# A change to a kernel

A Trainium2 kernel in raw Bass. Each change is traced through the code before it is run; then its result is given, and at the end why.

## The inputs

The reference program's inputs, by name, type and shape:

~~~text
x: float32 [3125, 256]
src: int32 [50000]
dst: int32 [50000]
L0_gnn_W: float32 [256, 256]
L0_gnn_att_src: float32 [8, 32]
L0_gnn_att_dst: float32 [8, 32]
L0_gnn_bias: float32 [256]
L0_gnn_gamma: float32 [256]
L0_gnn_beta: float32 [256]
L0_ffn_router_w: float32 [8, 256]
L0_ffn_w1: float32 [8, 682, 256]
L0_ffn_w2: float32 [8, 256, 682]
L0_ffn_w3: float32 [8, 682, 256]
L1_gnn_W: float32 [256, 256]
L1_gnn_b: float32 [256]
L1_ffn_W_fx: float32 [256, 512]
L1_ffn_b_fx: float32 [512]
L1_ffn_W_x: float32 [256, 512]
L1_ffn_b_x: float32 [512]
L1_ffn_W_slice: float32 [64, 64]
L1_ffn_b_slice: float32 [64]
L1_ffn_W_q: float32 [64, 64]
L1_ffn_W_k: float32 [64, 64]
L1_ffn_W_v: float32 [64, 64]
L1_ffn_W_out: float32 [512, 256]
L1_ffn_b_out: float32 [256]
L1_ffn_temperature: float32 [1, 8, 1, 1]
~~~

## The kernel

This version passes the check below. Parts that the changes do not touch are left out, as marked.

~~~python
from contextlib import ExitStack
import numpy as np
import concourse.bass as bass
from concourse import mybir
F32 = mybir.dt.float32
F32R = mybir.dt.float32r
I32 = mybir.dt.int32
U32 = mybir.dt.uint32
ALU = mybir.AluOpType
ACT = mybir.ActivationFunctionType
AX = mybir.AxisListType.X
N, C, E = 3125, 256, 50000
P, NT = 125, 25
TB = 5
H, D = 8, 32
EP = 128
ET = 392
SB = 14
# ... lines 19 to 26 left out
class Steps:
    def __init__(self, sem):
        self.sem, self.n, self.turn = sem, 0, None
    def __call__(self, eng, ins):
        ins.then_inc(self.sem, 1)
        self.n += 1
        eng.wait_ge(self.sem, self.n if self.turn is None else self.turn * self.k + self.n)
    def loop(self, turn, k):
        self.turn, self.k, self.first = turn, k, self.n
    def end(self, turns):
        assert self.n - self.first == self.k, (self.n - self.first, self.k)
        self.n, self.turn = self.first + self.k * turns, None
class Kernel:
# ... lines 40 to 43 left out
    def sb(self, name, shape, dt=F32, ctx=None):
        return (ctx or self.ctx).enter_context(self.nc.sbuf_tensor(name, shape, dt))
    def sem(self, name):
        s = self.nc.semaphore(name)
        if self.opened is None:
            return self.ctx.enter_context(s)
        self.opened.append(self.layer.enter_context(s))
        return self.opened[-1]
    def gather_sem(self, name):
        return self.ctx.enter_context(self.nc.semaphore(name))
# ... lines 54 to 63 left out
    def dram(self, name, shape, dt=F32):
        return self.nc.dram_tensor(name, shape, dt, kind=SCRATCH).ap()
SCRATCH = "Internal"
def setup(k):
    k.ps = [k.ctx.enter_context(k.nc.psum_tensor(f"bank{i}", [128, 512], F32)) for i in range(8)]
    k.ident = k.sb("ident", [128, 128])
    k.ones = k.sb("ones", [128, 128])
    k.res = k.sb("res", [P, NT, C])
# ... lines 72 to 74 left out
    k.node = k.sb("node", [P, NT])
    k.deg = k.sb("deg", [P, NT])
    k.main_row = k.sb("main_row", [P, NT], I32)
    k.chain_row = k.sb("chain_row", [P, NT], I32)
    k.start_row = k.sb("start_row", [P, NT], I32)
    k.src_e = k.sb("src_e", [EP, ET], I32)
# ... lines 81 to 83 left out
    k.joins = k.sb("joins", [128, ET])
    k.cont_q = k.sb("cont_q", [Q, J * EP])
    k.tile_dst = k.sb("tile_dst", [Q, J], I32)
    k.xh_tab = k.dram("xh_tab", [N, XW])
    k.adst_tab = k.dram("adst_tab", [N, H])
    k.adst_edge = k.dram("adst_edge", [ET * EP, H])
    k.gate = k.sb("gate", [P, 2, NT])
# ... lines 91 to 97 stand in the diff
    k.chains = k.dram("chains", [ET + 1, RW])
def tile_of(a, t):
    return a[:, bass.ds(t, 1), :].rearrange("p a c -> p (a c)")
def first_phase(k):
    nc, st = k.nc, k.steps
    ctx = ExitStack()
    with ctx:
        sb = lambda n, s, d=F32: k.sb(n, s, d, ctx)
        srcq_i, dstq_i = sb("srcq_i", [Q, J * EP], I32), sb("dstq_i", [Q, J * EP], I32)
# ... lines 107 to 111 left out
        before = sb("before", [P, NT])
        tile = sb("tile", [P, NT])
        tile_i = sb("tile_i", [P, NT], I32)
        window = sb("window", [P, NT, EP])
        start, end, last = sb("start", [P, NT]), sb("end", [P, NT]), sb("last", [P, NT])
        last_i, has, t0, t1 = sb("last_i", [P, NT], I32), sb("has", [P, NT]), sb("t0", [P, NT]), sb("t1", [P, NT])
# ... lines 118 to 125 left out
        mark = sb("mark", [1, 1])
# ... lines 127 to 133 left out
        x_in = k.sem("x_in")
# ... lines 135 to 141 left out
        windows_in = k.gather_sem("windows_in")
# ... lines 143 to 149 left out
        def _(sp):
# ... lines 151 to 160 left out
            sp.dma_start(k.start_tab[0:N].rearrange("(p t) -> p t", p=P), start[:, :]).then_inc(starts_out, 16)
            sp.dma_start(k.start_tab[N:N + 1].rearrange("(a b) -> a b", a=1), total[:, :]).then_inc(starts_out, 16)
            sp.wait_ge(starts_out, 32)
            sp.dma_start(end[:, :], k.start_tab[1:N + 1].rearrange("(p t) -> p t", p=P)).then_inc(ends_in, 16)
# ... lines 165 to 167 left out
        def _(act):
            act.dma_start(w[:, :, 0:C], k.a["L0_gnn_W"].rearrange("(a p) c -> p a c", p=128)).then_inc(w_in, 16)
            for i, name in enumerate(("L0_gnn_att_src", "L0_gnn_att_dst")):
                act.dma_start(att[:, i, :], k.a[name].rearrange("(a h) d -> a (h d)", a=1).to_broadcast([128, C])).then_inc(att_in, 16)
            act.dma_start(k.res[:, :, :], k.a["x"].rearrange("(p t) c -> p t c", p=P)).then_inc(x_in, 16)
            norm_roots(k, act, deviations, roots)
            act.sem_inc(xt_made, TB)
            with act.Fori(0, NT // TB) as i:
# ... lines 176 to 183 left out
        def _(pool):
            me = st["pool"]
            nc.gpsimd.memset(srcq_i[:, :], 0).then_inc(padded, 1)
            nc.gpsimd.memset(dstq_i[:, :], N).then_inc(padded, 1)
# ... lines 188 to 196 left out
            for t in range(NT):
                pool.indirect_dma_start(out=window[:, t, :], out_offset=None, in_=k.dst_pad.rearrange("(a b) -> a b", b=EP),
                                        in_offset=bass.IndirectOffsetOnAxis(ap=tile_i[:, t:t + 1], axis=0)).then_inc(windows_in, 16)
        @block.tensor
        def _(pe):
# ... lines 202 to 209 left out
            nc.tensor.matmul(k.ps[4][:, 0:ET], k.ident[:, 0:1].to_broadcast([128, 128]), k.dst_e[:, :], start=True, stop=True).then_inc(turned, 1)
            nc.tensor.matmul(k.ps[5][:, 0:ET], k.ident[:, EP - 1:EP].to_broadcast([128, 128]), k.dst_e[:, :], start=True, stop=True).then_inc(turned, 1)
            pe.sem_inc(xt_turned, TB)
            pe.sem_inc(projected, TB)
# ... lines 214 to 230 left out
        def _(dve):
# ... lines 232 to 242 left out
            for b, t in enumerate((k.dst_e, k.src_e, k.fwd_e, k.bwd_e)):
# ... lines 244 to 246 left out
                if b == 0:
                    dve.sem_inc(ends_b, 1)
# ... lines 249 to 251 left out
            dve.sem_inc(banks_read, 1)
# ... lines 253 to 261 left out
            dve.sem_inc(taken, TB)
# ... lines 263 to 267 left out
            dve.sem_inc(w_ready, 1)
            dve.wait_ge(x_in, 16)
            norm_stats(k, dve, deviations, roots)
            def norm_body(i):
                for s in range(TB):
# ... lines 273 to 276 left out
                    v.tensor_tensor(tile_of(k.res, t), tile_of(k.res, t), xn[:, s, :], ALU.add).then_inc(xn_made, 1)
# ... lines 278 to 322 left out
    v, me = k.nc.vector, k.steps["dve"]
# ... lines 324 to 337 left out
def spread_phase(k):
    nc, st = k.nc, k.steps
    ctx = ExitStack()
    with ctx:
        sb = lambda n, s, d=F32: k.sb(n, s, d, ctx)
# ... lines 343 to 345 left out
        firsts_in = k.gather_sem("firsts_in")
        starts_out, sparse_in = k.gather_sem("node_starts_out"), k.sem("sparse_in")
# ... lines 348 to 355 left out
        def _(pool):
            for t in range(NT):
                pool.indirect_dma_start(out=k.adst_edge, out_offset=bass.IndirectOffsetOnAxis(ap=k.start_row[:, t:t + 1], axis=0),
                                        in_=k.xh[:, t, XW:RW], in_offset=None, bounds_check=NO_ROW - 1, oob_is_err=False).then_inc(starts_out, 16)
            for j in range(J):
                pool.indirect_dma_start(out=firsts[:, j, :], out_offset=None, in_=k.adst_tab,
                                        in_offset=bass.IndirectOffsetOnAxis(ap=k.tile_dst[:, j:j + 1], axis=0)).then_inc(firsts_in, 16)
            for t in range(SB):
                pool.indirect_dma_start(out=k.slots[0][0][:, t, :], out_offset=None, in_=k.xh_tab,
                                        in_offset=bass.IndirectOffsetOnAxis(ap=k.src_e[:, t:t + 1], axis=0)).then_inc(k.slots[0][1], 16)
# ... lines 366 to 387 left out
R = 4
def rows_slots(k, name, width, slots, ctx):
    return [(k.sb(f"{name}_rows{s}", [EP, SB, width], F32, ctx), k.gather_sem(f"{name}_rows_in{s}")) for s in slots]
def edge_phase(k, name, table, weighted, here):
# ... lines 392 to 396 left out
    rows, rows_in = zip(*k.slots)
    with ctx:
        sb = lambda n, s, d=F32: k.sb(f"{name}_{n}", s, d, ctx)
        sem = lambda n: k.sem(f"{name}_{n}")
        ix = [sb(f"ix{s}", [EP, SB], I32) for s in range(R)]
# ... lines 402 to 410 left out
        ix_made, issuing = sem("ix_made"), sem("issuing")
# ... lines 412 to 418 left out
        def _(sp):
            out_rows = k.parts[0:ET * EP, 0:out_w].rearrange("(b t e) c -> e b t c", t=SB, e=EP)
            dst_rows = k.dst_pad.rearrange("(b e) -> b e", b=NB)
            sp.sem_inc(outs_free, 2)
            def load(b, s, guarded=True):
                if guarded:
                    sp.wait_ge(same_made, b)
                sp.dma_start(dstb[s][:, :], dst_rows[bass.ds(b, 1), :].to_broadcast([EP, SB * EP])).then_inc(dstb_in[s], 16)
            def store(b, s, turn):
# ... lines 428 to 430 left out
                sp.dma_start(out_rows[:, bass.ds(b, 1), :, :].rearrange("e b t c -> e (b t) c"), outs[s][:, :, :]).then_inc(outs_out[s], 16)
                sp.wait_ge(outs_out[s], 16 * turn + 16)
                sp.sem_inc(outs_free, 1)
# ... lines 434 to 443 left out
        def _(pool):
            def gather(b, s):
                pool.wait_ge(sums, b * SB + SB)
                nc.gpsimd.tensor_copy(ix[s][:, :], k.src_e[:, bass.ds(b * SB, SB)]).then_inc(ix_made, 1)
                pool.wait_ge(ix_made, b + 1 - here)
                pool.sem_inc(issuing, 1)
                for t in range(SB):
                    pool.indirect_dma_start(out=rows[s][:, t, :], out_offset=None, in_=table,
                                            in_offset=bass.IndirectOffsetOnAxis(ap=ix[s][:, t:t + 1], axis=0)).then_inc(rows_in[s], 16)
# ... lines 453 to 458 left out
        def _(dve):
            v, me = nc.vector, st["dve"]
            dve.sem_inc(same_made, 1)
            with dve.Fori(0, NB // R) as i:
                if weighted:
                    me.loop(i, 2 * R)
                for s in range(R):
# ... lines 466 to 468 left out
                    v.tensor_tensor(same[s % 2][:, :, :], dstb[s % 2][:, :].rearrange("p (t e) -> p t e", t=SB),
                                    k.dst_e[:, bass.ds(b * SB, SB)].rearrange("p (t a) -> p t a", a=1).to_broadcast([EP, SB, EP]),
                                    ALU.is_equal).then_inc(same_made, 1)
# ... lines 472 to 493 left out
        def _(pe):
            pe.sem_inc(sums, R * SB)
# ... lines 496 to 517 left out
        def _(act):
            act.sem_inc(taken, BK)
            act.sem_inc(weights_made, 1)
            with act.Fori(0, NB // R) as i:
                for s in range(R):
                    b = i * R + s
                    act.wait_ge(outs_free, b + 1)
                    if weighted:
# ... lines 526 to 530 left out
                        nc.scalar.activation(rows[s][:, :, C:C + H], shifted[:, :, :], ACT.Exp).then_inc(weights_made, 1)
# ... lines 532 to 534 left out
def gather_rows(pool, into, table, row, rows_in):
    for t in range(NT):
        pool.indirect_dma_start(out=into[:, t, :], out_offset=None, in_=table,
                                in_offset=bass.IndirectOffsetOnAxis(ap=row[:, t:t + 1], axis=0)).then_inc(rows_in, 16)
def chain_phase(k, name, weighted):
# ... lines 540 to 542 left out
    with ctx:
        sb = lambda n, s, d=F32: k.sb(f"{name}c_{n}", s, d, ctx)
        sem = lambda n: k.sem(f"{name}c_{n}")
# ... lines 546 to 570 left out
        def _(pool):
            if weighted:
# ... lines 573 to 575 left out
                pool.sem_inc(dummies, 1)
# ... lines 577 to 617 left out
        def _(dve):
# ... lines 619 to 652 left out
            dve.sem_inc(rows_made, 1)
def gat_node_phase(k):
# ... lines 655 to 657 left out
    with ctx:
        sb = lambda n, s, d=F32: k.sb(f"gn_{n}", s, d, ctx)
        sem = lambda n: k.sem(f"gn_{n}")
# ... lines 661 to 668 left out
        chains_in = k.gather_sem("gn_chains_in")
# ... lines 670 to 674 left out
        def _(sp):
            for i, name in enumerate(("L0_gnn_bias", "L0_gnn_gamma", "L0_gnn_beta")):
                sp.dma_start(rowv[:, i, :], k.a[name].rearrange("(a c) -> a c", a=1).to_broadcast([P, C])).then_inc(vecs_in, 16)
        @block.gpsimd
        def _(pool):
# ... lines 680 to 682 left out
            for i in range(BODIES):
                tiles = slice(i * TB, (i + 1) * TB)
                node = k.xh[:, tiles, 0:C]
                heads = node.rearrange("p t (h d) -> p t h d", h=H)
                st["pool"](pool, nc.gpsimd.tensor_tensor(heads, heads, wt[:, 2, tiles, :].rearrange("p t (h a) -> p t h a", a=1).to_broadcast([P, TB, H, D]), ALU.mult))
                nc.gpsimd.tensor_tensor(node, node, rowv[:, 0:1, :].to_broadcast([P, TB, C]), ALU.add).then_inc(own_made, 1)
# ... lines 689 to 706 left out
        def _(dve):
# ... lines 708 to 725 left out
            dve.sem_inc(weights_made, 1)
# ... lines 727 to 741 left out
            def over(row):
                return row.rearrange("p (a c) -> p a c", a=1).to_broadcast([P, TB, C])
# ... lines 744 to 747 left out
            v.tensor_scalar(var[:, :], k.ps[1][0:P, 0:C], 1.0 / N, EPS, ALU.mult, ALU.add).then_inc(dev, 1)
# ... lines 749 to 751 left out
            for i in range(BODIES):
# ... lines 753 to 755 left out
                m = v.tensor_tensor(k.res[:, tiles, :], k.res[:, tiles, :], feat, ALU.add)
            me(dve, m)
class Turning:
# ... lines 759 to 764 left out
    def on_tensor(self, pe, multiply):
        pe.sem_inc(self.turned, TB)
        pe.sem_inc(self.multiplied, TB)
        with pe.Fori(0, NT // TB) as i:
# ... lines 769 to 778 left out
    def on_scalar(self, act):
        act.sem_inc(self.kept, TB)
        with act.Fori(0, NT // TB) as i:
# ... lines 782 to 785 left out
    def on_vector(self, dve, fill, take, steps=0, after=None):
        me, bodies = self.k.steps["dve"], NT // TB
# ... lines 788 to 799 left out
        dve.sem_inc(self.taken, TB)
        fill_body(0)
        with dve.Fori(0, bodies - 1) as i:
# ... lines 803 to 807 left out
def normed(k, out, t):
    return k.nc.vector.tensor_scalar(out, tile_of(k.res, t), k.mv[:, bass.ds(t, 1), 0:1].rearrange("p a c -> p (a c)"),
                                     k.rstd[:, bass.ds(t, 1)], ALU.subtract, ALU.mult)
NE, HID = 8, 682
M = 128
NI = (2 * N + NE * (M - 1)) // M
HB = (0, HID // 4 * 2 + 2, HID)
HW = HB[1]
def router_phase(k):
    nc, st = k.nc, k.steps
    ctx = ExitStack()
    with ctx:
        sb = lambda n, s, d=F32: k.sb(f"r_{n}", s, d, ctx)
        sem = lambda n: k.sem(f"r_{n}")
# ... lines 822 to 825 left out
        oh = sb("oh", [P, 2, NT, NE])
        both, tot, inc, slot = (sb(n, [P, NT, NE]) for n in ("both", "tot", "inc", "slot"))
        expert, item, lane = sb("expert", [P, NE]), sb("item", [P, NI]), sb("lane", [P, M])
        peak, idx, den = sb("peak", [P, NT]), sb("idx", [P, NT]), sb("den", [P, NT])
        tiles, tiles_i, ends, begins = sb("tiles", [P, NE]), sb("tiles_i", [P, NE], I32), sb("ends", [P, NE]), sb("begins", [P, NE])
        pos, hi, lo = sb("pos", [P, 2, NT]), sb("hi", [P, 2, NT]), sb("lo", [P, 2, NT])
        hi_i = sb("hi_i", [P, 2, NT], I32)
        before = sb("before", [P, P])
# ... lines 834 to 839 stand in the diff
        block = ctx.enter_context(nc.Block())
        @block.sync
        def _(sp):
            sp.dma_start(rw[:, :], k.a["L0_ffn_router_w"]).then_inc(rw_in, 16)
            sp.dma_start(k.x1_tab.rearrange("(p t) c -> p t c", p=P), k.res[:, :, :]).then_inc(xn_out, 16)
            sp.wait_ge(logits_done, 1)
            sp.dma_start(k.xn_tab.rearrange("(p t) c -> p t c", p=P), xn1[:, :, :]).then_inc(xn_out, 16)
            sp.wait_ge(xn_out, 32)
        @block.gpsimd
        def _(pool):
            me = st["pool"]
            nc.gpsimd.iota(expert[:, :], pattern=[[1, NE]], base=0, channel_multiplier=0, allow_small_or_imprecise_dtypes=True)
            nc.gpsimd.iota(item[:, :], pattern=[[1, NI]], base=0, channel_multiplier=0, allow_small_or_imprecise_dtypes=True)
            nc.gpsimd.iota(lane[:, :], pattern=[[1, M]], base=0, channel_multiplier=0, allow_small_or_imprecise_dtypes=True)
# ... lines 854 to 857 left out
        def _(pe):
# ... lines 859 to 874 left out
            for j in range(2 * NT):
                m = nc.tensor.matmul(k.ps[2][:, 0:NI], at_lane[:, j, :], at_item[:, j, :], start=(j == 0), stop=(j == 2 * NT - 1))
# ... lines 877 to 884 left out
        def _(dve):
            v, me = nc.vector, st["dve"]
            def wide(a):
                return a[:, :].rearrange("p (t a) -> p t a", a=1).to_broadcast([P, NT, NE])
            def long(a):
                return a[:, :].rearrange("p (a e) -> p a e", a=1).to_broadcast([P, NT, NE])
# ... lines 891 to 900 left out
            dve.sem_inc(logits_done, 1)
# ... lines 902 to 909 left out
            me(dve, v.tensor_scalar(tiles[:, :], expert[:, :], -float(NE), None, ALU.add))
            for j in range(2):
                me(dve, v.tensor_reduce(k.gate[:, j, :], rest[:, :, :], AX, ALU.max))
                me(dve, v.tensor_tensor(hit[:, :, :], rest[:, :, :], wide(k.gate[:, j, :]), ALU.is_equal))
                me(dve, v.tensor_tensor(cand[:, :, :], hit[:, :, :], long(tiles), ALU.mult))
                me(dve, v.tensor_reduce(idx[:, :], cand[:, :, :], AX, ALU.min))
                me(dve, v.tensor_scalar(idx[:, :], idx[:, :], float(NE), None, ALU.add))
                me(dve, v.tensor_tensor(oh[:, j, :, :], wide(idx), long(expert), ALU.is_equal))
# ... lines 918 to 920 left out
            dve.sem_inc(chosen, 1)
            me(dve, v.scalar_tensor_tensor(out=den[:, :], in0=k.gate[:, 0, :], scalar=1e-9, in1=k.gate[:, 1, :], op0=ALU.add, op1=ALU.add))
            me(dve, v.reciprocal(den[:, :], den[:, :]))
            for j in range(2):
                v.tensor_tensor(k.gate[:, j, :], k.gate[:, j, :], den[:, :], ALU.mult)
# ... lines 926 to 930 left out
            me(dve, v.tensor_scalar(tiles[:, :], inc[:, NT - 1, :], float(M - 1), None, ALU.add))
            me(dve, v.tensor_copy(tiles_i[:, :], tiles[:, :]))
            me(dve, v.tensor_single_scalar(tiles_i[:, :], tiles_i[:, :], 7, ALU.logical_shift_right))
# ... lines 934 to 936 left out
            me(dve, v.tensor_scalar(begins[:, :], begins[:, :], float(M), None, ALU.mult))
# ... lines 938 to 942 left out
                me(dve, v.tensor_reduce(pos[:, j, :], cand[:, :, :], AX, ALU.add))
            me(dve, v.tensor_copy(k.place[:, :, :], pos[:, :, :]))
            me(dve, v.tensor_single_scalar(hi_i[:, :, :], k.place[:, :, :], 7, ALU.logical_shift_right))
            me(dve, v.tensor_copy(hi[:, :, :], hi_i[:, :, :]))
            me(dve, v.scalar_tensor_tensor(out=lo[:, :, :], in0=hi[:, :, :], scalar=-float(M), in1=pos[:, :, :], op0=ALU.mult, op1=ALU.add))
            v.tensor_tensor(at_lane[:, :, :], lane[:, :].rearrange("p (a m) -> p a m", a=1).to_broadcast([P, 2 * NT, M]),
                            lo[:, :, :].rearrange("p j (t a) -> p (j t) a", a=1).to_broadcast([P, 2 * NT, M]), ALU.is_equal)
# ... lines 950 to 957 stand in the diff
                                    ends[:, :].rearrange("p (a e) -> p a e", a=1).to_broadcast([P, NI, NE]), ALU.is_ge))
# ... lines 959 to 965 stand in the diff
    HH = HB[a + 1] - HB[a]
    BLOCKS = [(b, min(128, HH - 128 * b)) for b in range(-(-HH // 128))]
    with ctx:
        sb = lambda n, s, d=F32: k.sb(f"w{a}_{n}", s, d, ctx)
        sem = lambda n: k.sem(f"w{a}_{n}")
        raw = [[sb(f"raw{m}{s}", [128, 3, C] if m < 2 else [128, 2, HH]) for s in range(2)] for m in range(3)]
        come = [[sem(f"come{m}{s}") for s in range(2)] for m in range(3)]
# ... lines 973 to 975 left out
        def groups():
            for e in range(NE):
# ... lines 978 to 982 left out
                for blocks in (BLOCKS[0:2], BLOCKS[2:3]):
                    rows, b0 = blocks[0][1], blocks[0][0]
                    ins = [(raw[2][s][:, c, b * 128:b * 128 + n], (b - b0) * C + c * 128, 128) for b, n in blocks for c in range(2)]
                    yield e, 2, rows, ins, [t[0:rows, b0:b0 + len(blocks), e, :] for t in k.w2]
        def bank(n, rows, dst):
            if len(dst.shape) == 2:
                return k.ps[n % 8][0:rows, 0:HH]
            return k.ps[n % 8][0:rows, 0:dst.shape[1] * C].rearrange("p (b c) -> p b c", c=C)
# ... lines 991 to 1005 left out
        def _(pe):
            for n, (e, m, rows, ins, dst) in enumerate(groups()):
# ... lines 1008 to 1010 left out
                for x, at, w in ins:
                    t = nc.tensor.transpose(k.ps[n % 8][0:rows, at:at + w], x, k.ident[0:x.shape[0], 0:x.shape[0]])
                t.then_inc(turned, 1)
        @block.scalar
        def _(act):
            for n, (e, m, rows, ins, dst) in enumerate(groups()):
                act.wait_ge(turned, n + 1)
                nc.scalar.copy(dst[0], bank(n, rows, dst[0])).then_inc(high_made, 1)
        @block.vector
        def _(dve):
            for n, (e, m, rows, ins, dst) in enumerate(groups()):
                dve.wait_ge(high_made, n + 1)
                nc.vector.tensor_tensor(dst[1], bank(n, rows, dst[0]), dst[0], ALU.subtract).then_inc(low_made, 1)
def experts_phase(k, a):
    nc = k.nc
    ctx = ExitStack()
    HH = HB[a + 1] - HB[a]
    BLOCKS = [(b, min(128, HH - 128 * b)) for b in range(-(-HH // 128))]
    X = 4
# ... lines 1030 to 1036 stand in the diff
        h = [sb(f"h{s}", [M, HH]) for s in range(2)]
        ht = [[sb(f"ht{part}{s}", [128, 3, M], F32R) for part in ("high", "low")] for s in range(2)]
        y = [sb(f"y{s}", [M, C]) for s in range(2)]
# ... lines 1040 to 1046 stand in the diff
        TURN, UP, GATE, TH, DOWN = k.ps[0], k.ps[1:3], k.ps[3:5], k.ps[5], k.ps[6:8]
        PRODUCTS = ((0, 0), (0, 1), (1, 0))
        FULL = 2 * M
# ... lines 1050 to 1072 stand in the diff
                    for s in range(2):
                        store(i * 2 + s, s, i)
                        sp.sem_inc(y_free, 1)
            else:
                for s in range(2):
                    load(s, s)
                with sp.Fori(0, NI // 2 - 1) as i:
                    for s in range(2):
                        store(i * 2 + s, s, i)
                        load(i * 2 + s + 2, s)
                for s in range(2):
                    store(NI - 2 + s, s, NI // 2 - 1)
        def steps(eng, start, item, finish):
# ... lines 1086 to 1088 left out
            with eng.Fori(1, NI // X - 1) as j:
                for s in range(X):
                    item(j * X + s, s, j, True)
            for s in range(X):
                item(NI - X + s, s, NI // X - 1, s < X - 2)
            finish()
        @block.tensor
        def _(pe):
            pe.sem_inc(x_turned, X)
            pe.sem_inc(h_turned, 2)
            pe.sem_inc(up, 2)
            pe.sem_inc(down, 2)
            def expert(i):
                return pe.value_load(k.item_expert[0:1, bass.ds(i, 1)], min_val=0, max_val=NE - 1)
            experts = [None] * X
            def turn_x(i, s, turn):
                pe.wait_ge(x_in[s], 16 * turn + 16)
                pe.wait_ge(x_kept, i + 1)
                for c in range(2):
                    m = nc.tensor.transpose(TURN[:, c * M:(c + 1) * M], x[s][:, c * 128:(c + 1) * 128], k.ident[:, :])
                m.then_inc(x_turned, 1)
            def go_up(i, s, e):
                pe.wait_ge(x_kept, i + 2)
                pe.wait_ge(h_made, i + 1)
                for bank, w in ((UP[s], k.w1), (GATE[s], k.w3)):
                    n = 0
                    for c in range(2):
                        for px, pw in PRODUCTS:
                            m = nc.tensor.matmul(bank[:, 0:HH], xt[s][px][:, c, :], w[pw][:, c, bass.ds(e, 1), 0:HH].rearrange("p a h -> p (a h)"),
# ... lines 1118 to 1120 left out
            def turn_h(i, s):
                pe.wait_ge(h_made, i + 3)
                pe.wait_ge(h_kept, i + 1)
                for b, n in BLOCKS:
                    m = nc.tensor.transpose(TH[0:n, b * M:(b + 1) * M], h[s][:, b * 128:b * 128 + n], k.ident[:, :])
                m.then_inc(h_turned, 1)
            def go_down(i, s, e):
                pe.wait_ge(h_kept, i + 2)
                pe.wait_ge(y_kept, i + 1)
                j = 0
                for b, n in BLOCKS:
                    for ph, pw in PRODUCTS:
                        m = nc.tensor.matmul(DOWN[s][:, 0:C], ht[s][ph][0:n, b, :], k.w2[pw][0:n, b, bass.ds(e, 1), :].rearrange("p a c -> p (a c)"),
# ... lines 1134 to 1145 left out
            def item(i, x_slot, turn, more):
# ... lines 1147 to 1150 left out
                if more:
                    turn_x(i + 2, (x_slot + 2) % X, turn + (x_slot + 2) // X)
                turn_h(i - 1, 1 - s)
                go_down(i - 2, s, before)
            def finish():
                turn_h(NI - 1, 1)
                go_down(NI - 2, 0, experts[X - 2])
                go_down(NI - 1, 1, experts[X - 1])
            steps(pe, start, item, finish)
        def keep_y(eng, i, s, pair):
            eng.wait_ge(down, i + 3)
            if a == 0:
                eng.wait_ge(y_free, i + 1)
                nc.scalar.copy(y[s][:, :], DOWN[s][:, 0:C]).then_inc(y_kept, 1)
            else:
                eng.wait_ge(y_in[s], 16 * pair)
                nc.vector.tensor_tensor(y[s][:, :], y[s][:, :], DOWN[s][:, 0:C], ALU.add).then_inc(y_kept, 1)
        @block.scalar
        def _(act):
            if a == 0:
                act.sem_inc(y_kept, 2)
            def keep_x(i, s):
                act.wait_ge(x_turned, i + 1 + X)
                act.wait_ge(up, i + 1)
                nc.scalar.copy(xt[s][0][:, :, :].rearrange("p a m -> p (a m)"), TURN[:, 0:2 * M]).then_inc(x_high, 1)
# ... lines 1176 to 1179 left out
            def keep_h(i, s):
# ... lines 1181 to 1183 left out
                nc.scalar.copy(ht[s][0][0:TAIL, 2, :], TH[0:TAIL, FULL:FULL + M]).then_inc(h_high, 1)
# ... lines 1185 to 1192 left out
            def item(i, x_slot, turn, more):
# ... lines 1194 to 1198 left out
                if a == 0:
                    keep_y(act, i - 2, s, turn * (X // 2) + x_slot // 2)
            def finish():
                keep_h(NI - 1, 1)
                if a == 0:
                    keep_y(act, NI - 2, 0, NI // 2)
                    keep_y(act, NI - 1, 1, NI // 2)
            steps(act, start, item, finish)
        @block.vector
        def _(dve):
            v = nc.vector
            dve.sem_inc(h_made, 2)
            dve.sem_inc(x_kept, 1)
            dve.sem_inc(h_kept, 1)
            if a == 1:
                dve.sem_inc(y_kept, 2)
            def low_x(i, s):
                dve.wait_ge(x_high, i + 1)
                v.tensor_tensor(xt[s][1][:, :, :].rearrange("p a m -> p (a m)"), TURN[:, 0:2 * M], xt[s][0][:, :, :].rearrange("p a m -> p (a m)"), ALU.subtract).then_inc(x_kept, 1)
            def gate(i, s):
# ... lines 1219 to 1221 left out
            def low_h(i, s):
                dve.wait_ge(h_high, i + 1)
                v.tensor_tensor(ht[s][1][:, 0:2, :].rearrange("p b m -> p (b m)"), TH[:, 0:FULL], ht[s][0][:, 0:2, :].rearrange("p b m -> p (b m)"), ALU.subtract)
                v.tensor_tensor(ht[s][1][0:TAIL, 2, :], TH[0:TAIL, FULL:FULL + M], ht[s][0][0:TAIL, 2, :], ALU.subtract).then_inc(h_kept, 1)
            def start():
                low_x(0, 0)
                low_x(1, 1)
                gate(0, 0)
                low_x(2, 0)
                gate(1, 1)
                low_x(3, 1)
                low_h(0, 0)
            def item(i, x_slot, turn, more):
                s = x_slot % 2
                gate(i, s)
# ... lines 1237 to 1239 left out
                if a == 1:
                    keep_y(dve, i - 2, s, turn * (X // 2) + x_slot // 2)
            def finish():
                low_h(NI - 1, 1)
                if a == 1:
                    keep_y(dve, NI - 2, 0, NI // 2)
                    keep_y(dve, NI - 1, 1, NI // 2)
            steps(dve, start, item, finish)
def combine_phase(k):
    nc, st = k.nc, k.steps
    ctx = ExitStack()
    GROUPS = NT // TB
# ... lines 1252 to 1258 stand in the diff
        ys_in = [k.gather_sem(f"c_ys_in{g}") for g in range(GROUPS)]
        block = ctx.enter_context(nc.Block())
# ... lines 1261 to 1266 stand in the diff
                sp.dma_start(t[:, :, :], k.a[name].rearrange("(a p) c -> p a c", p=128)).then_inc(wx_in, 16)
            sp.dma_start(att["b_fx"][:, :], k.a["L1_ffn_b_fx"].rearrange("(a c) -> a c", a=1)).then_inc(small_in, 16)
            with nc.allow_non_contiguous_dma(reason="512 single values"):
                sp.dma_start(att["b_x"][:, :], k.a["L1_ffn_b_x"].rearrange("(a p) -> p a", p=128)).then_inc(small_in, 16)
            sp.dma_start(att["b_slice"][:, :, :], k.a["L1_ffn_b_slice"].rearrange("(a b c) -> a b c", a=1, b=1).to_broadcast([1, H, HD])).then_inc(small_in, 16)
            sp.dma_start(att["temp"][:, :], k.a["L1_ffn_temperature"].rearrange("a h b c -> a (h b c)")).then_inc(small_in, 16)
            sp.dma_start(att["temp_b"][:, :], k.a["L1_ffn_temperature"].rearrange("a h b c -> a (h b c)").to_broadcast([128, H])).then_inc(small_in, 16)
            sp.dma_start(att["b_out"][:, :], k.a["L1_ffn_b_out"].rearrange("(a c) -> a c", a=1).to_broadcast([P, C])).then_inc(bout_in, 16)
            sp.wait_ge(squares0, 1)
            for i, name in enumerate(("L1_ffn_W_slice", "L1_ffn_W_q", "L1_ffn_W_k", "L1_ffn_W_v")):
                for d in range(2):
                    sp.dma_start(att["square"][64 * d:64 * d + 64, i, 64 * d:64 * d + 64], k.a[name]).then_inc(squares_in, 16)
            table = k.xn_tab.rearrange("(p t) c -> p t c", p=P)
            for g in range(GROUPS):
                sp.wait_ge(normed_s, (g + 1) * TB)
                sp.dma_start(table[:, g * TB:(g + 1) * TB, :], xn[:, g * TB:(g + 1) * TB, :]).then_inc(out_done, 16)
            sp.wait_ge(out_done, 16 * GROUPS)
# ... lines 1284 to 1293 stand in the diff
        @block.vector
        def _(dve):
# ... lines 1296 to 1305 stand in the diff
            norm_factors(k, dve, deviations, roots)
            with dve.Fori(0, NT) as t:
                normed(k, tile_of(xn, t), t).then_inc(normed_s, 1)
HD = 64
NP = H * HD // 128
HG = H * HD
def gnn_node_phase(k):
    nc, st = k.nc, k.steps
    ctx = ExitStack()
    with ctx:
        sb = lambda n, s, d=F32: k.sb(f"n_{n}", s, d, ctx)
        sem = lambda n: k.sem(f"n_{n}")
# ... lines 1318 to 1329 left out
        chains_in = k.gather_sem("n_chains_in")
        block = ctx.enter_context(nc.Block())
        @block.sync
        def _(sp):
            sp.dma_start(w[:, :, :], k.a["L1_gnn_W"].rearrange("(a p) c -> p a c", p=128)).then_inc(w_in, 16)
            sp.dma_start(bias[:, :], k.a["L1_gnn_b"].rearrange("(a c) -> a c", a=1).to_broadcast([P, C])).then_inc(bias_in, 16)
# ... lines 1336 to 1378 left out
        def _(dve):
# ... lines 1380 to 1384 left out
            with dve.Fori(0, NT) as t:
                v.scalar_tensor_tensor(out=tile_of(k.res, t), in0=bias[:, :], scalar=part[:, bass.ds(t, 1)], in1=tile_of(k.res, t), op0=ALU.mult, op1=ALU.add)
# ... lines 1387 to 1399 left out
            v.tensor_tensor(r, r, temp[:, :].rearrange("p (h a) -> p h a", a=1).to_broadcast([1, H, HD]), ALU.mult).then_inc(prep, 1)
            for c in range(2):
                v.tensor_tensor(w_comb[:, c, :].rearrange("p (h g) -> p h g", h=H), k.ps[4 + c][:, :].rearrange("p (h g) -> p h g", h=H),
                                temp_b[:, :].rearrange("p (h a) -> p h a", a=1).to_broadcast([128, H, HD]), ALU.mult).then_inc(prep, 1)
# ... lines 1404 to 1415 left out
def attention_phase(k):
    nc, st = k.nc, k.steps
    ctx = ExitStack()
    with ctx:
        sb = lambda n, s, d=F32: k.sb(f"t_{n}", s, d, ctx)
        sem = lambda n: k.sem(f"t_{n}")
# ... lines 1422 to 1440 left out
        T, L, X, U = k.ps[0], (k.ps[1], k.ps[2]), k.ps[3], k.ps[4:8]
# ... lines 1442 to 1447 left out
        def _(sp):
            rows = k.out.rearrange("(p t) c -> p t c", p=P)
            with sp.Fori(0, NT // TB) as i:
                sp.wait_ge(joined, i * TB + TB)
                sp.dma_start(rows[:, bass.ds(i * TB, TB), :], k.res[:, bass.ds(i * TB, TB), :]).then_inc(stored, 16)
            sp.wait_ge(stored, 16 * (NT // TB))
        @block.gpsimd
        def _(pool):
# ... lines 1456 to 1459 left out
            def less_peak(t, s):
                pool.wait_ge(peaked, t + 1)
                g.tensor_tensor(logit[:, s, :, :], logit[:, s, :, :], peak[:, s, :].rearrange("p (h a) -> p h a", a=1).to_broadcast([P, H, HD]), ALU.subtract).then_inc(less, 1)
            def weigh(t, s):
                pool.wait_ge(summed, t + 1)
                g.tensor_tensor(logit[:, s, :, :], logit[:, s, :, :], total[:, s, :].rearrange("p (h a) -> p h a", a=1).to_broadcast([P, H, HD]), ALU.mult).then_inc(weighed, 1)
# ... lines 1466 to 1473 left out
        def _(pe):
            t_ = nc.tensor
            pe.wait_ge(xones, 2)
            def turn(t, s):
# ... lines 1478 to 1557 left out
        def _(act):
            a_ = nc.scalar
            norm_roots(k, act, deviations, roots)
            act.sem_inc(kept, 1)
            act.sem_inc(w_kept, 1)
# ... lines 1563 to 1568 left out
            def keep_w(t, s):
                act.wait_ge(w_turned, t + 1)
                a_.copy(wt[:, bass.ds(t, 1), :, :].rearrange("p b a n -> p (b a n)"), X[:, 0:NP * P]).then_inc(w_kept, 1)
# ... lines 1572 to 1586 left out
            a_.activation(score[:, :, :], score[:, :, :], ACT.Exp, scale=float(HD) ** -0.5).then_inc(mid_act, 1)
        @block.vector
        def _(dve):
# ... lines 1590 to 1592 left out
            dve.sem_inc(biased, 1)
# ... lines 1594 to 1634 left out
            v.tensor_tensor(token[:, :, :], k.ps[3][:, :].rearrange("p (a g) -> p a g", a=NP),
                            diag[:, :].rearrange("p (b g) -> p b g", b=1).to_broadcast([128, NP, 128]), ALU.mult).then_inc(mid, 1)
# ... lines 1637 to 1640 left out
            for d in range(2):
                rows = slice(64 * d, 64 * d + 64)
# ... lines 1643 to 1645 left out
            v.tensor_tensor(score[:, :, :], score[:, :, :], apeak[:, :].rearrange("p (a b) -> p a b", b=1).to_broadcast([128, NP, HD]), ALU.subtract).then_inc(mid_act, 1)
# ... lines 1647 to 1649 left out
            for d in range(2):
                rows = slice(64 * d, 64 * d + 64)
# ... lines 1652 to 1662 left out
            for t in range(NT):
                dve.wait_ge(result, t + 1)
                v.tensor_tensor(k.res[:, t, :], k.res[:, t, :], k.ps[t % 8][0:P, 0:C], ALU.add).then_inc(joined, 1)
def build(nc, out, **arrays):
    ctx = ExitStack()
    with ctx:
# ... lines 1669 to 1680 left out
        with ExitStack() as gat:
            k.xh = k.sb("xh_back", [P, NT, RW], F32, gat)
            k.mains, k.mains_in = k.sb("gat_mains", [P, NT, RW], F32, gat), k.gather_sem("gat_mains_in")
# ... lines 1684 to 1706 left out
        with ExitStack() as gnn:
            k.mains, k.mains_in = k.sb("gnn_mains", [P, NT, RW], F32, gnn), k.gather_sem("gnn_mains_in")
# ... lines 1709 to 1728 left out
~~~

## The check

Each version is built for the chip and then run in the instruction-level simulator with its race detector on. The run must end, and the outputs must be finite and agree with the reference within bounds. A version can fail by a data race, a semaphore race, a deadlock, NaN or inf, wrong values, a read of memory that it has not written, or a refusal by the build. The simulator fills memory that was never written with NaN and refuses most reads of bytes that still belong to an earlier tile.

## Change 1, to the kernel above

~~~diff
--- before.py
+++ after.py
@@ -91,7 +91,9 @@
     k.place = k.sb("place", [P, 2, NT], I32)
     k.item_expert = k.sb("item_expert", [1, NI], I32)
     k.slot_token = k.sb("slot_token", [M, NI], I32)
+    k.slot_row = k.sb("slot_row", [M, NI], I32)
     k.x1_tab, k.xn_tab, k.y_tab = k.dram("x1_tab", [N, C]), k.dram("xn_tab", [N, C]), k.dram("y_tab", [NI * M, C])
+    k.picks_tab = k.dram("picks_tab", [2 * N, C])
     k.dst_pad = k.dram("dst_pad", [ET * EP])
     k.start_tab = k.dram("start_tab", [N + 1])
     k.parts = k.dram("parts", [ET * EP + 1, RW])
@@ -834,6 +836,8 @@
         at_lane, at_item = sb("at_lane", [P, 2 * NT, M]), sb("at_item", [P, 2 * NT, NI])
         over = sb("over", [P, NI, NE])
         of_item = sb("of_item", [P, NI])
+        mark = sb("mark", [P, 2, NT])
+        code, code_i, none = sb("code", [M, NI]), sb("code_i", [M, NI], I32), sb("none", [M, NI])
         rw_in, rw_turned, rw_ready, deviations, roots = (sem(n) for n in ("rw_in", "rw_turned", "rw_ready", "deviations", "roots"))
         logits_done, xn_out, less_peak, exped, chosen, counted, places, tokens = (sem(n) for n in ("logits_done", "xn_out", "less_peak", "exped", "chosen", "counted", "places", "tokens"))
         iotas = sem("iotas")
@@ -950,8 +954,11 @@
             me(dve, v.tensor_tensor(at_item[:, :, :], item[:, :].rearrange("p (a m) -> p a m", a=1).to_broadcast([P, 2 * NT, NI]),
                                     hi[:, :, :].rearrange("p j (t a) -> p (j t) a", a=1).to_broadcast([P, 2 * NT, NI]), ALU.is_equal))
             for j in range(2):
+                m = v.tensor_scalar(mark[:, j, :], k.node[:, :], 2.0, float(2 + j), ALU.mult, ALU.add)
+            me(dve, m)
+            for j in range(2):
                 m = v.tensor_tensor(at_item[:, j * NT:(j + 1) * NT, :], at_item[:, j * NT:(j + 1) * NT, :],
-                                    k.node[:, :].rearrange("p (t a) -> p t a", a=1).to_broadcast([P, NT, NI]), ALU.mult)
+                                    mark[:, j, :].rearrange("p (t a) -> p t a", a=1).to_broadcast([P, NT, NI]), ALU.mult)
             me(dve, m)
             dve.sem_inc(places, 1)
             me(dve, v.tensor_tensor(over[:, :, :], item[:, :].rearrange("p (i a) -> p i a", a=1).to_broadcast([P, NI, NE]),
@@ -959,7 +966,12 @@
             me(dve, v.tensor_reduce(of_item[:, :], over[:, :, :], AX, ALU.add))
             me(dve, v.tensor_scalar(k.item_expert[:, :], of_item[0:1, :], float(NE - 1), None, ALU.min))
             dve.wait_ge(tokens, 1)
-            me(dve, v.tensor_copy(k.slot_token[:, :], k.ps[2][:, 0:NI]))
+            v.tensor_scalar(none[:, :], k.ps[2][:, 0:NI], 0.0, None, ALU.is_equal)
+            me(dve, v.tensor_scalar(code[:, :], k.ps[2][:, 0:NI], -2.0, 0.0, ALU.add, ALU.max))
+            me(dve, v.tensor_copy(code_i[:, :], code[:, :]))
+            me(dve, v.scalar_tensor_tensor(out=code[:, :], in0=none[:, :], scalar=float(2 * N), in1=code[:, :], op0=ALU.mult, op1=ALU.add))
+            v.tensor_copy(k.slot_row[:, :], code[:, :])
+            me(dve, v.tensor_single_scalar(k.slot_token[:, :], code_i[:, :], 1, ALU.logical_shift_right))
 def weights_phase(k, a):
     nc = k.nc
     ctx = ExitStack()
@@ -1030,7 +1042,7 @@
     with ctx:
         sb = lambda n, s, d=F32: k.sb(f"e{a}_{n}", s, d, ctx)
         sem = lambda n: k.sem(f"e{a}_{n}")
-        ix = [sb(f"ix{s}", [M, 1], I32) for s in range(X)]
+        done_out = [k.gather_sem(f"e{a}_done_out{s}") for s in range(2)]
         x = [sb(f"x{s}", [M, C]) for s in range(X)]
         xt = [[sb(f"xt{part}{s}", [128, 2, M], F32R) for part in ("high", "low")] for s in range(2)]
         gated = [sb(f"gated{s}", [M, HH]) for s in range(2)]
@@ -1040,7 +1052,7 @@
         x_in = [k.gather_sem(f"e{a}_x_in{s}") for s in range(X)]
         y_out = [sem(f"y_out{s}") for s in range(2)]
         y_in = [sem(f"y_in{s}") for s in range(2)]
-        ix_made, issuing, x_turned, x_high, x_kept = (sem(n) for n in ("ix_made", "issuing", "x_turned", "x_high", "x_kept"))
+        x_turned, x_high, x_kept = (sem(n) for n in ("x_turned", "x_high", "x_kept"))
         up, silued, h_made, h_turned, h_high, h_kept = (sem(n) for n in ("up", "silued", "h_made", "h_turned", "h_high", "h_kept"))
         down, y_kept, y_free = sem("down"), sem("y_kept"), sem("y_free")
         block = ctx.enter_context(nc.Block())
@@ -1050,23 +1062,33 @@
         TAIL = BLOCKS[2][1]
         @block.gpsimd
         def _(pool):
-            with pool.Fori(0, NI // X) as i:
-                for s in range(X):
-                    pool.wait_ge(x_turned, i * X + s + 1)
-                    nc.gpsimd.tensor_copy(ix[s][:, :], k.slot_token[:, bass.ds(i * X + s, 1)]).then_inc(ix_made, 1)
-                    pool.wait_ge(ix_made, i * X + s + 1)
-                    pool.sem_inc(issuing, 1)
-                    pool.indirect_dma_start(out=x[s][:, :], out_offset=None, in_=k.xn_tab,
-                                            in_offset=bass.IndirectOffsetOnAxis(ap=ix[s][:, 0:1], axis=0)).then_inc(x_in[s], 16)
+            def fetch(i):
+                pool.wait_ge(x_turned, i + 1)
+                pool.indirect_dma_start(out=x[i % X][:, :], out_offset=None, in_=k.xn_tab,
+                                        in_offset=bass.IndirectOffsetOnAxis(ap=k.slot_token[:, i:i + 1], axis=0)).then_inc(x_in[i % X], 16)
+            def send(i):
+                pool.wait_ge(y_kept, i + 3)
+                pool.indirect_dma_start(out=k.picks_tab, out_offset=bass.IndirectOffsetOnAxis(ap=k.slot_row[:, i:i + 1], axis=0),
+                                        in_=y[i % 2][:, :], in_offset=None, bounds_check=2 * N - 1, oob_is_err=False).then_inc(done_out[i % 2], 16)
+            for i in range(NI):
+                fetch(i)
+                if a == 1 and i >= X + 2:
+                    send(i - X - 2)
+            if a == 1:
+                for i in range(NI - X - 2, NI):
+                    send(i)
         @block.sync
         def _(sp):
             rows = k.y_tab.rearrange("(i p) c -> i p c", p=M)
             def load(i, s):
                 sp.dma_start(y[s][:, :], rows[bass.ds(i, 1), :, :].rearrange("a p c -> (a p) c")).then_inc(y_in[s], 16)
             def store(i, s, turn):
-                sp.wait_ge(y_kept, i + 3)
-                sp.dma_start(rows[bass.ds(i, 1), :, :].rearrange("a p c -> (a p) c"), y[s][:, :]).then_inc(y_out[s], 16)
-                sp.wait_ge(y_out[s], 16 * turn + 16)
+                if a == 0:
+                    sp.wait_ge(y_kept, i + 3)
+                    sp.dma_start(rows[bass.ds(i, 1), :, :].rearrange("a p c -> (a p) c"), y[s][:, :]).then_inc(y_out[s], 16)
+                    sp.wait_ge(y_out[s], 16 * turn + 16)
+                else:
+                    sp.wait_ge(done_out[s], 16 * turn + 16)
             if a == 0:
                 sp.sem_inc(y_free, 2)
                 with sp.Fori(0, NI // 2) as i:
@@ -1252,7 +1274,7 @@
     with ctx:
         sb = lambda n, s, d=F32: k.sb(f"c_{n}", s, d, ctx)
         sem = lambda n: k.sem(f"c_{n}")
-        ys = sb("ys", [P, 2, NT, C])
+        ys = sb("ys", [P, NT, 2, C])
         xn = sb("xn", [P, NT, C])
         x1_in, deviations, roots, normed_s, out_done = (sem(n) for n in ("x1_in", "deviations", "roots", "normed", "out_done"))
         squares0 = sem("squares0")
@@ -1261,6 +1283,9 @@
         @block.sync
         def _(sp):
             sp.dma_start(k.res[:, :, :], k.x1_tab.rearrange("(p t) c -> p t c", p=P)).then_inc(x1_in, 16)
+            picks = k.picks_tab.rearrange("(p t j) c -> p t j c", p=P, j=2)
+            for g in range(GROUPS):
+                sp.dma_start(ys[:, g * TB:(g + 1) * TB, :, :], picks[:, g * TB:(g + 1) * TB, :, :]).then_inc(ys_in[g], 16)
             att = k.att
             squares_in, wx_in, small_in, bout_in = k.att_in
             for t, name in ((att["w_x"], "L1_ffn_W_x"), (att["w_fx"], "L1_ffn_W_fx"), (att["w_out"], "L1_ffn_W_out")):
@@ -1284,10 +1309,6 @@
         @block.gpsimd
         def _(pool):
             nc.gpsimd.memset(k.att["square"][:, :, :], 0.0).then_inc(squares0, 1)
-            for t in range(NT):
-                for j in range(2):
-                    pool.indirect_dma_start(out=ys[:, j, t, :], out_offset=None, in_=k.y_tab,
-                                            in_offset=bass.IndirectOffsetOnAxis(ap=k.place[:, j, t:t + 1], axis=0)).then_inc(ys_in[t // TB], 16)
         @block.scalar
         def _(act):
             norm_roots(k, act, deviations, roots)
@@ -1296,10 +1317,10 @@
             v, me = nc.vector, st["dve"]
             dve.wait_ge(x1_in, 16)
             for g in range(GROUPS):
-                dve.wait_ge(ys_in[g], 16 * 2 * TB)
+                dve.wait_ge(ys_in[g], 16)
                 for j in range(2):
                     for t in range(g * TB, (g + 1) * TB):
-                        m = v.scalar_tensor_tensor(out=k.res[:, t, :], in0=ys[:, j, t, :], scalar=k.gate[:, j, t:t + 1], in1=k.res[:, t, :], op0=ALU.mult, op1=ALU.add)
+                        m = v.scalar_tensor_tensor(out=k.res[:, t, :], in0=ys[:, t, j, :], scalar=k.gate[:, j, t:t + 1], in1=k.res[:, t, :], op0=ALU.mult, op1=ALU.add)
                     me(dve, m)
                 for t in range(g * TB, (g + 1) * TB):
                     v.bn_stats(k.stats[:, t, :], k.res[:, t, :])
~~~

### Trace

1. The hunks, in order.
 - Setup adds `k.slot_row` [128, 56] I32 in SBUF and `k.picks_tab` [6250, 256] in DRAM.
 - The router allocates `mark`, `code`, `code_i`, `none`.
 - The router weights `at_item` by `mark` instead of `k.node`.
 - The router decodes `k.ps[2]` into `slot_row` and `slot_token`.
 - Experts drop `ix`, `ix_made`, `issuing` and add `done_out[0..1]`.
 - The Pool stream is unrolled into `fetch`, plus `send` for a == 1. The a == 1 `store` only waits on `done_out`.
 - Combine reshapes `ys` to [P, NT, 2, C], loads it from `picks_tab` on sp, drops 50 gathers, waits for 16 and indexes `ys[:, t, j, :]`.

2. Constants. NI = (6250 + 8*127)//128 = 7266//128 = 56. This is divisible by X = 4 and by 2, and X + 2 = 6.

3. Encoding. `mark[:, j, :]` = 2*node + 2 + j, so its values run from 2 to 6251. Both writes precede `me(dve, m)`, and the second's completion covers the first because VectorE is a strict FIFO. The `at_item` multiply reads it after that wait. Each (lane, item) cell sums at most one nonzero product, provided `place` is unique. The operands are F32, and 6251 needs 13 bits, which fp32 holds exactly. The broadcast shape [P, NT, NI] from `mark[:, j, :]` [P, NT] matches the old one.

4. Decoding, occupied slot, node 3124, j = 1: PSUM holds 6251, `none` = 0, `code` = max(6249, 0) = 6249, `code_i` = 6249. Then `code` += 0, `slot_row` = 6249 and `slot_token` = 6249 >> 1 = 3124. Smallest case, node 0, j = 0: PSUM 2, code 0, row 0, token 0. Empty slot: PSUM 0, `none` = 1, max(-2, 0) = 0, token 0, row 0 + 6250 = 6250. An empty slot therefore fetches token 0 and names a row one past the table.

5. Does any decode instruction read stale data on its own engine? The Trainium skill's VectorE page warns that back-to-back dependent ops need a semaphore. `none` is written without a wait, but its reader comes after `me` on `code` and `me` on `code_i`. The in-place `scalar_tensor_tensor` follows the wait on the `code_i` copy, so the read of `code` is over. The `slot_row` copy follows a wait. The shift reads `code_i`, finished two steps earlier, and writes another tensor. The final `me` is on the instruction after the `slot_row` copy and covers it. Each op has at most one PSUM input, and `dve.wait_ge(tokens, 1)` precedes the PSUM reads. These accesses are ordered.

6. Names and space. `r_mark` is distinct from first_phase's `mark` through the prefix. The router grows by 200 + 3*224 = 872 bytes per partition and the persistent set by 224, while experts give back the small `ix`. Several allocations are left out, so no total can be formed.

7. `fetch`, both halves. `pe.sem_inc(x_turned, X)` gives 4. fetch(0..3) pass at once, and fetch(4) waits for 5, meaning item 0 was transposed out of x[0]. fetch(55) waits for 56, meaning item 51 was turned, which used slot 3 as 55 does. The offsets come straight from `k.slot_token[:, i:i+1]`, written in the router's block and never rewritten here, so no per-slot copy needs protecting. In the printed lines nothing waits on `issuing` or `ix_made` in this phase. Lines 1086-1088 and others are left out.

8. `send`, a == 1. `y_kept` starts at 2, and send(i) waits for i + 3, meaning item i was kept. send(0) follows fetch(6), send(49) follows fetch(55), and the tail `range(50, 56)` sends 50..55. Each item is sent exactly once.

9. Can Pool, sp, VectorE and TensorE circle?
 - First trip: sp loads y 0 and 1, then waits for `done_out[0]` >= 16. Pool reaches send(0) after fetch(6), which needs item 2 turned. Item 2 is turned two items ahead in PE order and needs no send. keep_y(0) needs load(0) and down(0), so send(0) fires and load(2) follows.
 - Middle, i = 30: Pool sits in send(24) with fetch(30) issued. keep_y(24) belongs to item 26. PE item 26 turns x 28, already fetched, and go_down(24) needs y 22 kept. keep_y(24) needs load(24), hence send(22) done, which was issued two sends earlier.
 - Last: send(55) needs down(55), done in PE's `finish`, and load(55), which follows send(53). Everything is behind in queue order, so no cycle appears.

10. Is y[s] overwritten while the scatter reads it? send(i) posts 16 to `done_out[s]`. sp waits for 16*turn + 16 before load(i+2). Item 2 has turn 1 and needs 32; item 54 has turn 27 and needs 448. Two sends on one parity never overlap, because send(i+2) needs `y_kept` from load(i+2), which needs `done_out`. So partial increments cannot mix, the hazard the DMA page warns of. VectorE's write reaches sp through `y_kept`, Pool and `done_out`, so dropping sp's own `y_kept` wait loses nothing.

11. Does the a == 0 half still order? Its store is textually the old one, with `y_out` and `y_free` intact, and `done_out` stays unused there. The a == 1 loads read `y_tab` after that block, whose stores were awaited. `y_out` is merely idle for a == 1.

12. Scatter collisions. send(i) and send(i+1) can be in flight together into `picks_tab`. Their valid rows are 2*node + j, one per (node, j) choice, hence disjoint. Within one DMA the repeated index is only 6250, above `bounds_check=2 * N - 1` = 6249 with `oob_is_err=False`, so those lanes are dropped. The DMA page's duplicate-index rule concerns landed writes and is not triggered. Source [128, 256] and table row 256 agree.

13. Is every picks row written before combine reads it? There are 3125*2 choices, each at one place, and the padded tile count is at most 56. All 6250 rows are hit. sp leaves experts only after `done_out[0]` and `done_out[1]` reach 448, so all landed.

14. Combine layout. "(p t j) c" with P = 125, j = 2 gives row 50p + 2t + j = 2(25p + t) + j, which fits node = 25p + t as used for `x` and `x1_tab`. The line filling `k.node` is left out, but the former code used it as a row of `xn_tab`, stored "(p t) c". Group g moves [125, 5, 2, 256] on both sides, partitions in dim 0.

15. Waits in combine. `ys_in[g]` gets one DMA of 16, and VectorE waits for 16. The old 160 went with the ten gathers removed per group. `ys[:, t, j, :]` matches the new order, and gate j pairs with choice j. Pool keeps only the memset that feeds `squares0`; sp waits on that later, with no loop back. Nothing else printed reads `ys`.

16. Weighing. No fault was found. The riskiest new access is the reload of y[s] behind the scatter, closed by `sp.wait_ge(done_out[s], 16 * turn + 16)`. Next is the unordered set of scatters, closed by unique rows and the bounds check. Remaining doubt lies in SBUF space and left-out lines. The forecast is that the version passes.

Verdict before the run: it passes the check (chance of passing: 88 in 100).

### Result

The version passed the check. It also gave the right result on a Trainium2 chip.

## Why change 1 passed

A near version deadlocked:

~~~text
DeadlockException: Deadlock detected!
simulate(): machine quiescent with 8 timeline(s) still parked — deadlock:
  Core 0: PL waits for DVE, DVE waits for ACT, ACT waits for PE, PE waits for PL.
  The program has branches, so an instruction said to be still to come may never run.
  Core 0: PL is stuck at I-11196 (FusedRegOps, just before kernel.py:1077): e1_y_kept (Sem169) is 2 and must be >= 3. DVE I-7597 (TensorTensor, kernel.py:1203) would add 1, but comes 4 instructions after I-7591, where DVE is stuck; 11 more instructions would add to it.
[cut]
~~~

From that version to this one (the hunks that bear on the fault; 2 others are left out):

~~~diff
--- before.py
+++ after.py
@@ -1066,30 +1063,19 @@
         @block.gpsimd
         def _(pool):
-            def fetch(i, s):
+            def fetch(i):
                 pool.wait_ge(x_turned, i + 1)
-                nc.gpsimd.tensor_copy(ix[s][:, :], k.slot_token[:, bass.ds(i, 1)]).then_inc(ix_made, 1)
-                pool.wait_ge(ix_made, i + 1)
-                pool.sem_inc(issuing, 1)
-                pool.indirect_dma_start(out=x[s][:, :], out_offset=None, in_=k.xn_tab,
-                                        in_offset=bass.IndirectOffsetOnAxis(ap=ix[s][:, 0:1], axis=0)).then_inc(x_in[s], 16)
-            def send(i, s):
+                pool.indirect_dma_start(out=x[i % X][:, :], out_offset=None, in_=k.xn_tab,
+                                        in_offset=bass.IndirectOffsetOnAxis(ap=k.slot_token[:, i:i + 1], axis=0)).then_inc(x_in[i % X], 16)
+            def send(i):
                 pool.wait_ge(y_kept, i + 3)
-                nc.gpsimd.tensor_copy(to[s][:, :], k.slot_row[:, bass.ds(i, 1)]).then_inc(to_made, 1)
-                pool.wait_ge(to_made, i + 1)
-                pool.indirect_dma_start(out=k.picks_tab, out_offset=bass.IndirectOffsetOnAxis(ap=to[s][:, 0:1], axis=0),
-                                        in_=y[s][:, :], in_offset=None, bounds_check=2 * N - 1, oob_is_err=False).then_inc(done_out[s], 16)
-            if a == 0:
-                with pool.Fori(0, NI // X) as i:
-                    for s in range(X):
-                        fetch(i * X + s, s)
-            else:
-                for s in range(X):
-                    fetch(s, s)
-                with pool.Fori(0, NI // X - 1) as i:
-                    for s in range(X):
-                        send(i * X + s, s % 2)
-                        fetch(i * X + s + X, s)
-                for s in range(X):
-                    send(NI - X + s, s % 2)
+                pool.indirect_dma_start(out=k.picks_tab, out_offset=bass.IndirectOffsetOnAxis(ap=k.slot_row[:, i:i + 1], axis=0),
+                                        in_=y[i % 2][:, :], in_offset=None, bounds_check=2 * N - 1, oob_is_err=False).then_inc(done_out[i % 2], 16)
+            for i in range(NI):
+                fetch(i)
+                if a == 1 and i >= X + 2:
+                    send(i - X - 2)
+            if a == 1:
+                for i in range(NI - X - 2, NI):
+                    send(i)
         @block.sync
         def _(sp):
~~~

The easiest break is Pool's single queue, which both feeds `x` and drains `y` when a == 1. In PE's `item(i, ...)`, `turn_x(i + 2, ...)` comes before `go_down(i - 2, s, before)`. `down` for item 0 therefore needs x 4 fetched first. The code sets the rule: `fetch(i+4)` must be ahead of `send(i)` on Pool.

The near version issued fetches 0..3 and then `send(i * X + s, s % 2)` before `fetch(i * X + s + X, s)`, so send(0) stood before fetch(4). Its message matches: Pool is stuck with `e1_y_kept` at 2, needing 3, which is send(0)'s `pool.wait_ge(y_kept, i + 3)`. Pool waits for DVE, DVE for ACT, ACT for PE and PE for Pool. The exact PE wait is not printed; likely it is `pe.wait_ge(x_in[s], 16 * turn + 16)` in `turn_x(4, ...)`.

Here `if a == 1 and i >= X + 2:` with `send(i - X - 2)` puts fetch(6) before send(0) and fetch(i+6) before send(i), two more than needed. The longer lead is safe too: fetch(6) needs `x_turned` 7, so x 2 turned, which PE does ahead of `turn_x(4, ...)` and so before the `go_down` that send(0) awaits. The removed index copies are not what closed the cycle.

The trace in hindsight. Step 9 decided it: at i = 30 it put fetch(30) before send(24), noted that PE's item 26 turns x 28, "already fetched", ahead of go_down(24), and found no cycle. Step 16, though, named the reload of `y[s]` as riskiest, while the near run shows the fetch/send order was; step 9's first trip also left out the decisive need of x 4. Steps 6, 7 and 14 rested partly on left-out lines (allocations, the start of `steps`, the fill of `k.node`). The pass settles the space doubt and the row order for this build.

To carry over. When one in-order queue both supplies a pipeline's inputs and drains its outputs, count how many inputs the consumer takes before it yields the output awaited, and check that that many fetches are issued before the first drain.
